# A change to a kernel

A Trainium2 kernel in Tile for eight cores. Each change is traced through the code before it is run; then its result is given, and at the end why.

## The inputs

From the reference program:

~~~python
kernel_name = 'mk_adj_resnorm_d4_adj_64_a9a1d7'
~~~

The reference program's inputs, by name, type and shape, before any split over the cores:

~~~text
x: bfloat16 [8, 2048, 64]
adj: bfloat16 [2048, 2048]
L0_gnn_embedding: bfloat16 [2048, 16]
L0_gnn_weight: bfloat16 [16, 3, 64, 64]
L0_gnn_bias: bfloat16 [16, 64]
L1_gnn_net_params: bfloat16 [8192]
L2_gnn_weight_self: bfloat16 [64, 64]
L2_gnn_weight_neighbor: bfloat16 [64, 64]
L2_gnn_bias: bfloat16 [64]
L3_gnn_weight: bfloat16 [320, 64]
L3_gnn_bias: bfloat16 [64]
~~~

## The kernel

This version passes the check below.

~~~python
import concourse.bass as bass
import concourse.tile as tile
from concourse import mybir
BF = mybir.dt.bfloat16
F32 = mybir.dt.float32
ALU = mybir.AluOpType
ACT = mybir.ActivationFunctionType
BL = (4, 4, 4, 2, 1, 1)
ET = mybir.EngineType
EPS = 1e-5
def input_shard_spec():
    return {"x": (("core_a", "core_b", "hbm"), None, None)}
def kernel(tc, ins, outs):
    nc = tc.nc
    x, adj = ins["x"], ins["adj"]
    emb, w0, b0 = ins["L0_gnn_embedding"], ins["L0_gnn_weight"], ins["L0_gnn_bias"]
    w1 = ins["L1_gnn_net_params"]
    w2s, w2n, b2 = ins["L2_gnn_weight_self"], ins["L2_gnn_weight_neighbor"], ins["L2_gnn_bias"]
    w3, b3 = ins["L3_gnn_weight"], ins["L3_gnn_bias"]
    out = outs[0]
    def bc(ap, axis, n):
        shape = list(ap.shape)
        shape.insert(axis, n)
        return ap.unsqueeze(axis).to_broadcast(shape)
    with tc.tile_pool(name="const", bufs=1) as cp, \
         tc.tile_pool(name="data", bufs=1) as dp, \
         tc.tile_pool(name="work", bufs=3) as wp, \
         tc.tile_pool(name="small", bufs=4) as sp, \
         tc.tile_pool(name="psum", bufs=1, space=bass.MemoryType.PSUM) as pp:
        def mm(o, lhsT, rhs, start):
            nc.tensor.matmul(o, lhsT, rhs, start=start, stop=True, skip_group_check=True)
        def v64(ps):
            return ps.rearrange("p (t f) -> p t f", f=64)
        def big(name):
            return pp.tile([128, 512], F32, tag="big", bufs=4, name=name)
        def wk(name, dt=F32, n=512):
            return pp.tile([128, n], dt, tag="wk", bufs=4, name=name)
        comb = cp.tile([128, 16, 128], BF, name="comb")
        W = cp.tile([128, 8, 3, 64], BF, name="W")
        Rc = cp.tile([128, 64], BF, name="Rc")
        bt = cp.tile([128, 64], BF, name="bt")
        AT = cp.tile([128, 16, 2048], BF, name="AT")
        w0v = w0.rearrange("(j h) k i o -> h k i j o", h=2)
        def loadW(k):
            for h in range(2):
                nc.sync.dma_start(W[h * 64:(h + 1) * 64, :, k, :], w0v[h][k])
        def loadA(k):
            r = slice(b0s[k] * 128, (b0s[k] + BL[k]) * 128)
            nc.sync.dma_start_transpose(AT[:, :, r], adj[r, :])
        b0s = [sum(BL[:k]) for k in range(len(BL))]
        nc.sync.dma_start(comb[:, :, 64:80], emb.rearrange("(t p) d -> p t d", p=128))
        nc.sync.dma_start(comb[:, :, 0:64], x[0].rearrange("(t p) f -> p t f", p=128))
        loadW(0)
        loadW(2)
        nc.sync.dma_start(bt[64:80, :], b0[:, :])
        loadA(0)
        loadW(1)
        for k in range(1, len(BL)):
            loadA(k)
        BD = cp.tile([128, 7, 128], BF, name="BD")
        raw = cp.tile([128, 7, 64], BF, name="raw")
        w1v = w1.rearrange("(l f g) -> f l g", l=2, f=64)
        w3v = w3.rearrange("(k i) o -> i k o", k=5)
        braw = cp.tile([128, 2, 64], BF, name="braw")
        nc.gpsimd.memset(comb[:, :, 80:128], 0.0)
        ident = cp.tile([128, 128], BF, name="ident")
        nc.vector.memset(ident[:], 0.0)
        Sel = cp.tile([128, 8, 2, 64], BF, name="Sel")
        nc.vector.memset(Sel[:], 0.0)
        SelX = cp.tile([128, 2, 64], BF, name="SelX")
        nc.vector.memset(SelX[:], 0.0)
        nc.gpsimd.affine_select(out=ident[:], in_=ident[:], compare_op=ALU.not_equal, fill=1.0,
                                base=0, pattern=[[-1, 128]], channel_multiplier=1)
        nc.gpsimd.affine_select(out=SelX[:], in_=SelX[:], compare_op=ALU.not_equal, fill=1.0, base=0,
                                pattern=[[0, 2], [-1, 64]], channel_multiplier=1)
        nc.gpsimd.affine_select(out=Sel[:], in_=Sel[:], compare_op=ALU.not_equal, fill=1.0, base=-64,
                                pattern=[[-2, 8], [-1, 2], [0, 64]], channel_multiplier=1)
        nc.vector.memset(BD[:], 0.0)
        for h in range(2):
            s = slice(h * 64, (h + 1) * 64)
            nc.sync.dma_start(BD[s, 0:2, s], w1v)
            nc.sync.dma_start(raw[s, 0, :], w2n[:, :])
            nc.sync.dma_start(raw[s, 1, :], w2s[:, :])
            nc.sync.dma_start(raw[s, 2:7, :], w3v)
        nc.sync.dma_start(braw[0:1, 0, :], b2[None, :])
        nc.sync.dma_start(braw[0:1, 1, :], b3[None, :])
        def centre(eng, dst, src, S, axis, n):
            eng.scalar_tensor_tensor(dst, bc(S, axis, 64), -1.0 / 64, src, ALU.mult, ALU.add)
        Wx = cp.tile([128, 8, 64], BF, name="Wx")
        Wm = cp.tile([128, 8, 64], BF, name="Wm")
        Wa = cp.tile([128, 8, 64], BF, name="Wa")
        Wd = wp.tile([128, 8, 64], F32, tag="Wd", bufs=1, name="Wd")
        Sw = cp.tile([128, 3, 8], F32, name="Sw")
        Sb = cp.tile([128, 1], F32, name="Sb")
        AX = mybir.AxisListType.X
        def prepRc():
            nc.vector.memset(Rc[:], 0.0)
            nc.vector.tensor_scalar(Rc[0:64, :], ident[0:64, 0:64], -1.0 / 64, None, ALU.add)
            nc.vector.tensor_reduce(Sb[64:80, :], bt[64:80, :], AX, ALU.add)
            nc.vector.scalar_tensor_tensor(Rc[64:80, :], Sb[64:80, :].to_broadcast([16, 64]), -1.0 / 64,
                                           bt[64:80, :], ALU.mult, ALU.add)
        def prepWx():
            nc.vector.tensor_tensor(Wd[:], W[:, :, 0, :], W[:, :, 2, :], ALU.subtract)
            nc.vector.tensor_reduce(Sw[:, 0, :], Wd[:], AX, ALU.add)
            centre(nc.vector, Wx[:], Wd[:], Sw[:, 0, :], 2, 8)
        def prepW(k, dst):
            nc.vector.tensor_reduce(Sw[:, k, :], W[:, :, k, :], AX, ALU.add)
            centre(nc.vector, dst[:], W[:, :, k, :], Sw[:, k, :], 2, 8)
        pre = cp.tile([128, 5, 64], F32, name="pre")
        Sp = cp.tile([128, 5], F32, name="Sp")
        Sr = cp.tile([128, 2], F32, name="Sr")
        brow = cp.tile([128, 2, 4, 64], BF, name="brow")
        ones = cp.tile([128, 128], BF, name="ones")
        eps = cp.tile([128, 1], F32, name="eps")
        nc.vector.memset(eps[:], EPS)
        def prepRest():
            eng = nc.gpsimd
            for h in range(2):
                s = slice(h * 64, (h + 1) * 64)
                eng.tensor_copy(pre[s, 0, :], raw[s, 0, :])
                eng.tensor_tensor(pre[s, 1, :], raw[s, 1, :], ident[s, s], ALU.add)
                eng.tensor_tensor(pre[s, 3, :], raw[s, 3, :], raw[s, 5, :], ALU.add)
                eng.tensor_tensor(pre[s, 4, :], raw[s, 4, :], raw[s, 6, :], ALU.add)
                eng.tensor_tensor(pre[s, 2, :], raw[s, 2, :], pre[s, 4, :], ALU.subtract)
                eng.tensor_tensor(pre[s, 2, :], pre[s, 2, :], ident[s, s], ALU.add)
                eng.tensor_tensor(pre[s, 4, :], pre[s, 4, :], pre[s, 4, :], ALU.add)
            eng.memset(brow[:], 0.0)
            eng.memset(ones[:], 0.0)
            eng.memset(ones[0:1, :], 1.0)
            nc.vector.tensor_reduce(Sp[:], pre[:], AX, ALU.add)
            nc.vector.tensor_reduce(Sr[0:1, :], braw[0:1], AX, ALU.add)
            for h in range(2):
                s = slice(h * 64, (h + 1) * 64)
                centre(nc.vector, BD[s, 2:7, s], pre[s], Sp[s], 2, 5)
            for k in range(2):
                nc.vector.scalar_tensor_tensor(brow[0:1, k], bc(Sr[0:1, k:k + 1].to_broadcast([1, 64]), 1, 4),
                                               -1.0 / 64, bc(braw[0:1, k], 1, 4), ALU.mult, ALU.add)
        E = cp.tile([128, 8, 2048], BF, name="E")
        xT2 = cp.tile([128, 2048], BF, name="xT2")
        rT = cp.tile([128, 2048], BF, name="rT")
        Ax = dp.tile([128, 16, 2, 64], BF, name="Ax")
        x1 = dp.tile([128, 16, 64], BF, name="x1")
        x2 = dp.tile([128, 16, 64], BF, name="x2")
        x3 = dp.tile([128, 16, 128], BF, name="x3")
        z = dp.tile([128, 16, 64], BF, name="z")
        u = [dp.tile([128, 16, 64], BF, name="u%d" % i) for i in range(4)]
        r3 = z
        xo = dp.tile([128, 4, 256], BF, name="xo")
        xT_2 = dp.tile([128, 16, 128], BF, name="xT_2")
        xT_3 = dp.tile([128, 2048], BF, name="xT_3")
        nc.gpsimd.memset(x3[:, :, 64:128], 0.0)
        ev = E[:, 0:4, :].rearrange("p a b -> p (a b)").rearrange("p (r q) -> p r q", r=8)
        def flat(ap):
            return ap.rearrange("p a b -> p (a b)")
        def ln_stats(ps):
            ss = sp.tile([128, 4], F32, tag="ss", name="ss")
            rs = sp.tile([128, 4], F32, tag="rs", name="rs")
            for t in range(4):
                jk = sp.tile([128, 64], BF, tag="jk", name="jk")
                nc.scalar.activation(jk[:], ps[:, t, :], ACT.Square, scale=0.125,
                                     accum_out=ss[:, t:t + 1])
            return ss, rs
        def ln_apply(ps, dst, st):
            ss, rs = st
            nc.scalar.activation(ss[:], ss[:], ACT.Sqrt, bias=eps[:])
            nc.vector.reciprocal(rs[:], ss[:])
            nc.vector.tensor_tensor(dst, ps, bc(rs[:], 2, 64), ALU.mult)
        def ln_full(y, dst):
            st = sp.tile([128, 4, 6], F32, tag="st", name="st")
            ag = sp.tile([128, 4, 2], F32, tag="ag", name="ag")
            rs = sp.tile([128, 4], F32, tag="rs", name="rs")
            for t in range(4):
                nc.vector.bn_stats(st[:, t, :], y[:, t, :])
            for t in range(4):
                nc.vector.bn_aggr(ag[:, t, :], st[:, t, :])
            nc.scalar.activation(rs[:], ag[:, :, 1], ACT.Sqrt, bias=eps[:])
            nc.vector.reciprocal(rs[:], rs[:])
            for t in range(4):
                nc.vector.tensor_scalar(dst[:, t, :], y[:, t, :], ag[:, t, 0:1], rs[:, t:t + 1],
                                        ALU.subtract, ALU.mult)
        def trblock(src, b, dstT):
            dv = wp.tile([128, 2, 128], BF, tag="xTb", name="xTb") if dstT is None else dstT[:, 2 * b:2 * b + 2, :]
            pt = wk("pt", BF, 256)
            for pr in range(2):
                t = b * 4 + pr * 2
                nc.tensor.transpose(pt[:, pr * 128:(pr + 1) * 128], flat(src[:, t:t + 2, :]), ident[:])
            nc.scalar.copy(dv[:, :, :], pt[:].rearrange("p (a q) -> p a q", q=128))
            return dv
        def projblock(dv, w, udst, b):
            pu = wk("pu")
            for pr in range(2):
                mm(pu[:, pr * 128:(pr + 1) * 128], dv[:, pr, :], BD[:, w, :], pr == 0)
            nc.scalar.copy(udst[:, b * 4:(b + 1) * 4, :], v64(pu[:, 0:256]))
        def dupT(src, n, name):
            pt = wk("pd")
            for t in range(n):
                mm(pt[:, t * 128:(t + 1) * 128], flat(src(t)), ident[:], t == 0)
            o = wp.tile([128, 512], BF, tag="dT", bufs=3, name=name)
            nc.scalar.copy(o[:, 0:n * 128], pt[:, 0:n * 128])
            return o[:, 0:n * 128]
        def newY():
            return wp.tile([128, 8, 512], BF, tag="Y", bufs=4, name="Y")
        def ymul(Y, src, T0, n, np=2):
            s = slice(T0 * 128, (T0 + n) * 128)
            q = slice((T0 % 4) * 128, (T0 % 4 + n) * 128)
            nv = 8 - np
            if np:
                nc.gpsimd.tensor_tensor(Y[:, nv:8, q], E[:, nv:8, s], bc(src, 1, np), ALU.mult)
            nc.vector.tensor_tensor(Y[:, 0:nv, q], E[:, 0:nv, s], bc(src, 1, nv), ALU.mult)
        out0 = []
        def o0(T):
            return out0[T // 8][:, (T % 8) * 64:(T % 8 + 1) * 64]
        def ymm(Y, T0, n, wt):
            for T in range(T0, T0 + n):
                for j in range(8):
                    mm(o0(T), Y[:, j, (T % 4) * 128:(T % 4 + 1) * 128], wt[:, j, :], False)
        def residual(g):
            for T in range(g * 4, g * 4 + 4):
                if T % 8 == 0:
                    out0.append(big("out0"))
                mm(o0(T), rT[:, T * 128:(T + 1) * 128], Rc[:], T % 8 == 0)
        def etr(g):
            pa = wk("pa", BF, 512)
            for t in range(4):
                nc.tensor.transpose(pa[:, t * 128:(t + 1) * 128], comb[:, g * 4 + t, :], ident[:])
            nc.scalar.copy(rT[:, g * 512:(g + 1) * 512], pa[:])
        def esel(g):
            gs = slice(g * 512, (g + 1) * 512)
            for i in (0, 1, 2, 3, -1, 4, 5, 6, 7):
                pb = wk("pe")
                mm(pb[:], flat(SelX[:]) if i < 0 else flat(Sel[:, i]), rT[:, gs], True)
                if i < 0:
                    nc.vector.tensor_copy(xT2[:, gs], pb[:])
                elif i in (2, 5):
                    nc.vector.tensor_copy(E[:, i, gs], pb[:])
                else:
                    nc.scalar.copy(E[:, i, gs], pb[:])
        def xmul(g):
            Y = newY()
            ymul(Y, xT2[:, g * 512:(g + 1) * 512], g * 4, 4)
            return Y
        def xmm(Y, g):
            residual(g)
            ymm(Y, g * 4, 4, Wx)
        def hop1(k):
            ph = wk("hop1")
            n = BL[k]
            for t in range(n):
                T = b0s[k] + t
                for m in range(16):
                    mm(ph[:, t * 64:(t + 1) * 64], AT[:, m, T * 128:(T + 1) * 128], comb[:, m, 0:64],
                       t == 0 and m == 0)
            nc.scalar.copy(Ax[:, b0s[k]:b0s[k] + n], bc(v64(ph[:, 0:n * 64]), 2, 2))
        def dup1(k, Y, np=2):
            d = dupT(lambda t: Ax[:, b0s[k] + t], BL[k], "AxT")
            ymul(Y, d, b0s[k], BL[k], np)
        hop2 = []
        def hop2pairs(k):
            lo, hi = b0s[k], b0s[k] + BL[k]
            for T in range(hi):
                hb = T // 8
                st = len(hop2) <= hb
                if st:
                    hop2.append(big("hop2"))
                for m in (range(lo, hi) if T < lo else range(hi)):
                    mm(hop2[hb][:, (T % 8) * 64:(T % 8 + 1) * 64], AT[:, m, T * 128:(T + 1) * 128],
                       Ax[:, m, 0, :], st)
                    st = False
        def dup2(g):
            AAx = wp.tile([128, 4, 2, 64], BF, tag="AAx", bufs=4, name="AAx")
            hv = v64(hop2[g // 2][:, (g % 2) * 256:(g % 2 + 1) * 256])
            nc.scalar.activation(AAx[:], bc(hv, 2, 2), ACT.Copy, scale=2.0)
            return AAx
        man = tc.manual_schedule(engines={ET.PE, ET.DVE, ET.Activation, ET.Pool})
        man.__enter__()
        prepRc()
        etr(0)
        etr(1)
        esel(0)
        prepWx()
        Yx = {0: xmul(0)}
        etr(2)
        esel(1)
        Yx[1] = xmul(1)
        xmm(Yx[0], 0)
        etr(3)
        esel(2)
        Yx[2] = xmul(2)
        xmm(Yx[1], 1)
        hop1(0)
        esel(3)
        Yx[3] = xmul(3)
        xmm(Yx[2], 2)
        hop2pairs(0)
        Y1 = {0: newY()}
        dup1(0, Y1[0])
        xmm(Yx[3], 3)
        prepW(1, Wm)
        hop1(1)
        ymm(Y1[0], 0, 4, Wm)
        Y1[1] = newY()
        dup1(1, Y1[1])
        hop2pairs(1)
        prepW(2, Wa)
        ymm(Y1[1], 4, 4, Wm)
        hop1(2)
        Y1[2] = newY()
        dup1(2, Y1[2])
        hop2pairs(2)
        hop1(3)
        Y1[3] = newY()
        dup1(3, Y1[3])
        hop2pairs(3)
        hop1(4)
        hop2pairs(4)
        hop1(5)
        hop2pairs(5)
        ORDER = [(0, 0), (0, 1), (0, 2), (0, 3), (1, 0), (1, 1), (1, 2), (2, 0), (3, 0),
                 (1, 3), (2, 1), (3, 1), (2, 2), (3, 2), (2, 3), (3, 3)]
        events = {}
        clock = [0]
        def at(i, fn):
            events.setdefault(i, []).append(fn)
        def run_events():
            for fn in events.pop(clock[0], []):
                fn()
        def hop(src, pre, post, perm=False):
            acc = [None] * 2
            cnt = [0] * 4
            def half(nb):
                return acc[nb // 2][:, (nb % 2) * 256:(nb % 2 + 1) * 256]
            for (mb, nb) in ORDER:
                run_events()
                st = False
                if acc[nb // 2] is None:
                    acc[nb // 2] = big("acc")
                    st = True
                if mb == 0 and pre is not None:
                    pre(nb, half(nb), st)
                    st = False
                for nt in range(4):
                    T = nb * 4 + nt
                    if perm:
                        cols = bass.ds(nb * 512 + nt, 128, step=4)
                    else:
                        cols = slice(T * 128, (T + 1) * 128)
                    for mt in range(4):
                        m = mb * 4 + mt
                        mm(half(nb)[:, nt * 64:(nt + 1) * 64], AT[:, m, cols], src[:, m, :], st)
                        st = False
                cnt[nb] += 1
                if cnt[nb] == 4:
                    post(nb, half(nb))
                clock[0] += 1
        def later(i, src, b, dstT, w, udst, gap=1):
            box = []
            at(i, lambda: box.append(trblock(src, b, dstT)))
            at(i + gap, lambda: projblock(box[0], w, udst, b))
        aa = [dup2(0), dup2(1)]
        d0 = dupT(lambda t: aa[0][:, t], 4, "AAT")
        Y2 = [newY()]
        ymul(Y2[0], d0, 0, 4)
        d1 = dupT(lambda t: aa[1][:, t], 4, "AAT")
        ymm(Y1[2], 8, 4, Wm)
        Y2.append(newY())
        ymul(Y2[1], d1, 4, 4)
        aa += [dup2(2), dup2(3)]
        dup1(4, Y1[3], 0)
        dup1(5, Y1[3], 0)
        ymm(Y2[0], 0, 4, Wa)
        st0 = ln_stats(v64(out0[0][:, 0:256]))
        ymm(Y1[3], 12, 4, Wm)
        def lnx(g, st):
            ln_apply(v64(out0[g // 2][:, (g % 2) * 256:(g % 2 + 1) * 256]), x1[:, g * 4:(g + 1) * 4, :], st)
        def stats(g):
            return ln_stats(v64(out0[g // 2][:, (g % 2) * 256:(g % 2 + 1) * 256]))
        d2 = dupT(lambda t: aa[2][:, t], 4, "AAT")
        Y2.append(newY())
        ymul(Y2[2], d2, 8, 4, 1)
        lnx(0, st0)
        ymm(Y2[1], 4, 4, Wa)
        st1 = stats(1)
        d3 = dupT(lambda t: aa[3][:, t], 4, "AAT")
        Y2.append(newY())
        ymul(Y2[3], d3, 12, 4, 1)
        lnx(1, st1)
        projblock(trblock(x1, 0, None), 0, u[0], 0)
        ymm(Y2[2], 8, 4, Wa)
        st2 = stats(2)
        lnx(2, st2)
        dv1 = trblock(x1, 1, None)
        def blk3():
            ymm(Y2[3], 12, 4, Wa)
            lnx(3, stats(3))
        at(1, lambda: projblock(dv1, 0, u[0], 1))
        at(2, blk3)
        later(4, x1, 2, None, 0, u[0])
        later(6, x1, 3, None, 0, u[0])
        prepRest()
        def post1a(nb, ps):
            nc.scalar.activation(z[:, nb * 4:(nb + 1) * 4, :], v64(ps), ACT.Relu)
            later(clock[0] + 3, z, nb, None, 1, u[1])
        hop(u[0], None, post1a)
        def post1b(nb, ps):
            y = wp.tile([128, 4, 64], F32, tag="y", name="y")
            nc.vector.scalar_tensor_tensor(y[:], v64(ps), 0.0, x1[:, nb * 4:(nb + 1) * 4, :],
                                           ALU.max, ALU.add)
            ln_full(y, x2[:, nb * 4:(nb + 1) * 4, :])
            later(clock[0] + 6, x2, nb, xT_2, 2, u[2])
        hop(u[1], None, post1b)
        def pre2(nb, ps, st):
            mm(ps, ones[:], flat(brow[:, 0]), st)
        def post2(nb, ps):
            for pr in range(2):
                mm(ps[:, pr * 128:(pr + 1) * 128], xT_2[:, 2 * nb + pr, :], BD[:, 3, :], False)
            st = ln_stats(v64(ps))
            ln_apply(v64(ps), x3[:, nb * 4:(nb + 1) * 4, 0:64], st)
            def tr3():
                pt = wk("pt", BF, 512)
                for t in range(4):
                    nc.tensor.transpose(pt[:, t * 128:(t + 1) * 128], x3[:, nb * 4 + t, :], ident[:])
                nc.vector.tensor_copy(xT_3[:, nb * 512:(nb + 1) * 512], pt[:])
            def pj3():
                pu = wk("pu")
                for t in range(4):
                    mm(pu[:, t * 64:(t + 1) * 64], xT_3[:, nb * 512 + t * 128:nb * 512 + (t + 1) * 128],
                       BD[:, 6, 0:64], t == 0)
                nc.scalar.copy(u[3][:, nb * 4:(nb + 1) * 4, :], v64(pu[:, 0:256]))
            at(clock[0] + 5, tr3)
            at(clock[0] + 6, pj3)
        hop(u[2], pre2, post2)
        def post3a(nb, ps):
            for t in range(4):
                mm(ps[:, t * 64:(t + 1) * 64], xT_3[:, nb * 512 + t * 128:nb * 512 + (t + 1) * 128],
                   BD[:, 5, 0:64], False)
            nc.scalar.copy(r3[:, nb * 4:(nb + 1) * 4, :], v64(ps))
        hop(u[3], None, post3a)
        def pre3(nb, ps, st):
            mm(ps, ones[:], flat(brow[:, 1]), st)
            for t in range(4):
                mm(ps[:, t * 64:(t + 1) * 64], xT_3[:, bass.ds(nb * 512 + t, 128, step=4)], BD[:, 4, 0:64], False)
        def post3b(nb, ps):
            st = ln_stats(v64(ps))
            ln_apply(v64(ps), v64(xo[:, nb, :]), st)
        hop(r3, pre3, post3b, perm=True)
        man.__exit__(None, None, None)
        with tc.collective(replica_groups=[list(range(8))], shared_outs=[ev], sems=4) as cc:
            for b in range(4):
                s = slice(b * 256, (b + 1) * 256)
                cc.remote_dma_broadcast_einops(ev[:, :, s], xo[:, b, :],
                                               remote_sem=cc.sems[b], repeat="R p f -> S p R f")
            for b in range(4):
                s = slice(b * 256, (b + 1) * 256)
                cc.wait_inc(cc.sems[b], 16, acquire=[ev[:, :, s]])
                o = out[:, b * 512:(b + 1) * 512, :].rearrange("r (p j) f -> p r (j f)", j=4)
                nc.sync.dma_start(o, ev[:, :, s])
~~~

## The check

Each version is built for the chip and then run in the instruction-level simulator with its race detector on. The run must end, and the outputs must be finite and agree with the reference within bounds. A version can fail by a data race, a semaphore race, a deadlock, NaN or inf, wrong values, a read of memory that it has not written, or a refusal by the build. The simulator fills memory that was never written with NaN and refuses most reads of bytes that still belong to an earlier tile. Tile gives a tile its slot at its first write; tiles of one tag take their slots in the order in which the code first writes them, while other ready work may be reordered; a deadlock over slots is found when the kernel is built.

## Change 1, to the kernel above

~~~diff
--- before.py
+++ after.py
@@ -32,14 +32,17 @@
         def v64(ps):
             return ps.rearrange("p (t f) -> p t f", f=64)
         def big(name):
-            return pp.tile([128, 512], F32, tag="big", bufs=4, name=name)
+            return pp.tile([128, 512], F32, tag="big", bufs=5, name=name)
         def wk(name, dt=F32, n=512):
-            return pp.tile([128, n], dt, tag="wk", bufs=4, name=name)
-        comb = cp.tile([128, 16, 128], BF, name="comb")
+            return pp.tile([128, n], dt, tag="wk", bufs=3, name=name)
+        xn = cp.tile([128, 16, 64], BF, name="xn")
         W = cp.tile([128, 8, 3, 64], BF, name="W")
-        Rc = cp.tile([128, 64], BF, name="Rc")
-        bt = cp.tile([128, 64], BF, name="bt")
+        Rx = cp.tile([128, 64], BF, name="Rx")
+        Re = cp.tile([128, 64], BF, name="Re")
+        bt = cp.tile([16, 64], BF, name="bt")
         AT = cp.tile([128, 16, 2048], BF, name="AT")
+        xT2 = cp.tile([128, 2048], BF, name="xT2")
+        eT = cp.tile([128, 2048], BF, name="eT")
         w0v = w0.rearrange("(j h) k i o -> h k i j o", h=2)
         def loadW(k):
             for h in range(2):
@@ -48,12 +51,19 @@
             r = slice(b0s[k] * 128, (b0s[k] + BL[k]) * 128)
             nc.sync.dma_start_transpose(AT[:, :, r], adj[r, :])
         b0s = [sum(BL[:k]) for k in range(len(BL))]
-        nc.sync.dma_start(comb[:, :, 64:80], emb.rearrange("(t p) d -> p t d", p=128))
-        nc.sync.dma_start(comb[:, :, 0:64], x[0].rearrange("(t p) f -> p t f", p=128))
+        warm = cp.tile([128, 128], BF, name="warm")
+        nc.vector.memset(warm[:], 0.0)
+        nc.vector.memset(eT[:, 0:1024], 0.0)
+        nc.gpsimd.memset(eT[:, 1024:2048], 0.0)
+        for h in range(2):
+            nc.sync.dma_start_transpose(xT2[h * 64:(h + 1) * 64, :], x[0])
+            if h == 0:
+                nc.sync.dma_start_transpose(eT[0:16, :], emb[:, :])
         loadW(0)
         loadW(2)
-        nc.sync.dma_start(bt[64:80, :], b0[:, :])
+        nc.sync.dma_start(bt[:], b0[:, :])
         loadA(0)
+        nc.sync.dma_start(xn[:], x[0].rearrange("(t p) f -> p t f", p=128))
         loadW(1)
         for k in range(1, len(BL)):
             loadA(k)
@@ -62,18 +72,17 @@
         w1v = w1.rearrange("(l f g) -> f l g", l=2, f=64)
         w3v = w3.rearrange("(k i) o -> i k o", k=5)
         braw = cp.tile([128, 2, 64], BF, name="braw")
-        nc.gpsimd.memset(comb[:, :, 80:128], 0.0)
         ident = cp.tile([128, 128], BF, name="ident")
         nc.vector.memset(ident[:], 0.0)
         Sel = cp.tile([128, 8, 2, 64], BF, name="Sel")
         nc.vector.memset(Sel[:], 0.0)
-        SelX = cp.tile([128, 2, 64], BF, name="SelX")
-        nc.vector.memset(SelX[:], 0.0)
+        eps = cp.tile([128, 1], F32, name="eps")
+        nc.vector.memset(eps[:], EPS)
+        wsq = cp.tile([128, 1], F32, name="wsq")
+        nc.scalar.activation(wsq[:], eps[:], ACT.Sqrt)
         nc.gpsimd.affine_select(out=ident[:], in_=ident[:], compare_op=ALU.not_equal, fill=1.0,
                                 base=0, pattern=[[-1, 128]], channel_multiplier=1)
-        nc.gpsimd.affine_select(out=SelX[:], in_=SelX[:], compare_op=ALU.not_equal, fill=1.0, base=0,
-                                pattern=[[0, 2], [-1, 64]], channel_multiplier=1)
-        nc.gpsimd.affine_select(out=Sel[:], in_=Sel[:], compare_op=ALU.not_equal, fill=1.0, base=-64,
+        nc.gpsimd.affine_select(out=Sel[:], in_=Sel[:], compare_op=ALU.not_equal, fill=1.0, base=0,
                                 pattern=[[-2, 8], [-1, 2], [0, 64]], channel_multiplier=1)
         nc.vector.memset(BD[:], 0.0)
         for h in range(2):
@@ -93,12 +102,13 @@
         Sw = cp.tile([128, 3, 8], F32, name="Sw")
         Sb = cp.tile([128, 1], F32, name="Sb")
         AX = mybir.AxisListType.X
-        def prepRc():
-            nc.vector.memset(Rc[:], 0.0)
-            nc.vector.tensor_scalar(Rc[0:64, :], ident[0:64, 0:64], -1.0 / 64, None, ALU.add)
-            nc.vector.tensor_reduce(Sb[64:80, :], bt[64:80, :], AX, ALU.add)
-            nc.vector.scalar_tensor_tensor(Rc[64:80, :], Sb[64:80, :].to_broadcast([16, 64]), -1.0 / 64,
-                                           bt[64:80, :], ALU.mult, ALU.add)
+        def prepR():
+            nc.vector.memset(Rx[:], 0.0)
+            nc.vector.memset(Re[:], 0.0)
+            nc.vector.tensor_scalar(Rx[0:64, :], ident[0:64, 0:64], -1.0 / 64, None, ALU.add)
+            nc.vector.tensor_reduce(Sb[0:16, :], bt[:], AX, ALU.add)
+            nc.vector.scalar_tensor_tensor(Re[0:16, :], Sb[0:16, :].to_broadcast([16, 64]), -1.0 / 64,
+                                           bt[:], ALU.mult, ALU.add)
         def prepWx():
             nc.vector.tensor_tensor(Wd[:], W[:, :, 0, :], W[:, :, 2, :], ALU.subtract)
             nc.vector.tensor_reduce(Sw[:, 0, :], Wd[:], AX, ALU.add)
@@ -111,8 +121,6 @@
         Sr = cp.tile([128, 2], F32, name="Sr")
         brow = cp.tile([128, 2, 4, 64], BF, name="brow")
         ones = cp.tile([128, 128], BF, name="ones")
-        eps = cp.tile([128, 1], F32, name="eps")
-        nc.vector.memset(eps[:], EPS)
         def prepRest():
             eng = nc.gpsimd
             for h in range(2):
@@ -136,8 +144,6 @@
                 nc.vector.scalar_tensor_tensor(brow[0:1, k], bc(Sr[0:1, k:k + 1].to_broadcast([1, 64]), 1, 4),
                                                -1.0 / 64, bc(braw[0:1, k], 1, 4), ALU.mult, ALU.add)
         E = cp.tile([128, 8, 2048], BF, name="E")
-        xT2 = cp.tile([128, 2048], BF, name="xT2")
-        rT = cp.tile([128, 2048], BF, name="rT")
         Ax = dp.tile([128, 16, 2, 64], BF, name="Ax")
         x1 = dp.tile([128, 16, 64], BF, name="x1")
         x2 = dp.tile([128, 16, 64], BF, name="x2")
@@ -175,9 +181,15 @@
                 nc.vector.bn_aggr(ag[:, t, :], st[:, t, :])
             nc.scalar.activation(rs[:], ag[:, :, 1], ACT.Sqrt, bias=eps[:])
             nc.vector.reciprocal(rs[:], rs[:])
-            for t in range(4):
-                nc.vector.tensor_scalar(dst[:, t, :], y[:, t, :], ag[:, t, 0:1], rs[:, t:t + 1],
-                                        ALU.subtract, ALU.mult)
+            nm = sp.tile([128, 4], F32, tag="nm", name="nm")
+            nc.vector.scalar_tensor_tensor(nm[:], ag[:, :, 0], -1.0, rs[:], ALU.mult, ALU.mult)
+            for t in (0, 1):
+                nc.scalar.activation(dst[:, t, :], y[:, t, :], ACT.Identity,
+                                     scale=rs[:, t:t + 1], bias=nm[:, t:t + 1])
+            nc.gpsimd.tensor_scalar(dst[:, 2, :], y[:, 2, :], ag[:, 2, 0:1], rs[:, 2:3],
+                                    ALU.subtract, ALU.mult)
+            nc.vector.tensor_scalar(dst[:, 3, :], y[:, 3, :], ag[:, 3, 0:1], rs[:, 3:4],
+                                    ALU.subtract, ALU.mult)
         def trblock(src, b, dstT):
             dv = wp.tile([128, 2, 128], BF, tag="xTb", name="xTb") if dstT is None else dstT[:, 2 * b:2 * b + 2, :]
             pt = wk("pt", BF, 256)
@@ -195,126 +207,127 @@
             pt = wk("pd")
             for t in range(n):
                 mm(pt[:, t * 128:(t + 1) * 128], flat(src(t)), ident[:], t == 0)
-            o = wp.tile([128, 512], BF, tag="dT", bufs=3, name=name)
+            o = wp.tile([128, 512], BF, tag="dT", bufs=4, name=name)
             nc.scalar.copy(o[:, 0:n * 128], pt[:, 0:n * 128])
             return o[:, 0:n * 128]
         def newY():
             return wp.tile([128, 8, 512], BF, tag="Y", bufs=4, name="Y")
-        def ymul(Y, src, T0, n, np=2):
+        def ymul(Y, src, T0, n, cuts=((0, 2, 1), (2, 8, 0))):
             s = slice(T0 * 128, (T0 + n) * 128)
             q = slice((T0 % 4) * 128, (T0 % 4 + n) * 128)
-            nv = 8 - np
-            if np:
-                nc.gpsimd.tensor_tensor(Y[:, nv:8, q], E[:, nv:8, s], bc(src, 1, np), ALU.mult)
-            nc.vector.tensor_tensor(Y[:, 0:nv, q], E[:, 0:nv, s], bc(src, 1, nv), ALU.mult)
+            for (lo, hi, pool) in cuts:
+                eng = nc.gpsimd if pool else nc.vector
+                eng.tensor_tensor(Y[:, lo:hi, q], E[:, lo:hi, s], bc(src, 1, hi - lo), ALU.mult)
         out0 = []
+        def o0g(g):
+            return out0[g % 2][:, (g // 2) * 256:(g // 2 + 1) * 256]
         def o0(T):
-            return out0[T // 8][:, (T % 8) * 64:(T % 8 + 1) * 64]
+            return o0g(T // 4)[:, (T % 4) * 64:(T % 4 + 1) * 64]
         def ymm(Y, T0, n, wt):
             for T in range(T0, T0 + n):
                 for j in range(8):
                     mm(o0(T), Y[:, j, (T % 4) * 128:(T % 4 + 1) * 128], wt[:, j, :], False)
-        def residual(g):
-            for T in range(g * 4, g * 4 + 4):
-                if T % 8 == 0:
-                    out0.append(big("out0"))
-                mm(o0(T), rT[:, T * 128:(T + 1) * 128], Rc[:], T % 8 == 0)
-        def etr(g):
-            pa = wk("pa", BF, 512)
-            for t in range(4):
-                nc.tensor.transpose(pa[:, t * 128:(t + 1) * 128], comb[:, g * 4 + t, :], ident[:])
-            nc.scalar.copy(rT[:, g * 512:(g + 1) * 512], pa[:])
-        def esel(g):
+        def xmm(Y, T):
+            st = T in (0, 4)
+            if st:
+                out0.append(big("out0"))
+            mm(o0(T), xT2[:, T * 128:(T + 1) * 128], Rx[:], st)
+            mm(o0(T), eT[:, T * 128:(T + 1) * 128], Re[:], False)
+            ymm(Y, T, 1, Wx)
+        def egroup(g, fill):
             gs = slice(g * 512, (g + 1) * 512)
-            for i in (0, 1, 2, 3, -1, 4, 5, 6, 7):
-                pb = wk("pe")
-                mm(pb[:], flat(SelX[:]) if i < 0 else flat(Sel[:, i]), rT[:, gs], True)
-                if i < 0:
-                    nc.vector.tensor_copy(xT2[:, gs], pb[:])
-                elif i in (2, 5):
-                    nc.vector.tensor_copy(E[:, i, gs], pb[:])
+            xs = xT2[:, gs]
+            Y = newY()
+            for j in range(8):
+                pb = big("pe") if j % 4 == 3 else wk("pe")
+                mm(pb[:], flat(Sel[:, j]), eT[:, gs], True)
+                if j in (3, 6):
+                    nc.vector.tensor_copy(E[:, j, gs], pb[:])
                 else:
-                    nc.scalar.copy(E[:, i, gs], pb[:])
-        def xmul(g):
-            Y = newY()
-            ymul(Y, xT2[:, g * 512:(g + 1) * 512], g * 4, 4)
+                    nc.scalar.copy(E[:, j, gs], pb[:])
+                if j == 1:
+                    ymul(Y, xs, g * 4, 4, ((0, 1, 1), (1, 2, 1)))
+                if j in (3, 6, 7):
+                    lo, hi = {3: (2, 4), 6: (4, 6), 7: (6, 8)}[j]
+                    ymul(Y, xs, g * 4, 4, ((lo, hi, 0),))
+                if j % 2 == 1 and fill:
+                    fill.pop(0)()
             return Y
-        def xmm(Y, g):
-            residual(g)
-            ymm(Y, g * 4, 4, Wx)
         def hop1(k):
             ph = wk("hop1")
             n = BL[k]
             for t in range(n):
                 T = b0s[k] + t
                 for m in range(16):
-                    mm(ph[:, t * 64:(t + 1) * 64], AT[:, m, T * 128:(T + 1) * 128], comb[:, m, 0:64],
+                    mm(ph[:, t * 64:(t + 1) * 64], AT[:, m, T * 128:(T + 1) * 128], xn[:, m, :],
                        t == 0 and m == 0)
             nc.scalar.copy(Ax[:, b0s[k]:b0s[k] + n], bc(v64(ph[:, 0:n * 64]), 2, 2))
-        def dup1(k, Y, np=2):
+        def dup1(k, Y, cuts=((0, 2, 1), (2, 8, 0))):
             d = dupT(lambda t: Ax[:, b0s[k] + t], BL[k], "AxT")
-            ymul(Y, d, b0s[k], BL[k], np)
+            ymul(Y, d, b0s[k], BL[k], cuts)
         hop2 = []
-        def hop2pairs(k):
-            lo, hi = b0s[k], b0s[k] + BL[k]
-            for T in range(hi):
-                hb = T // 8
-                st = len(hop2) <= hb
-                if st:
-                    hop2.append(big("hop2"))
-                for m in (range(lo, hi) if T < lo else range(hi)):
-                    mm(hop2[hb][:, (T % 8) * 64:(T % 8 + 1) * 64], AT[:, m, T * 128:(T + 1) * 128],
-                       Ax[:, m, 0, :], st)
-                    st = False
-        def dup2(g):
+        def h2(T, ms):
+            hb = T // 8
+            st = len(hop2) <= hb
+            if st:
+                hop2.append(big("hop2"))
+            for m in ms:
+                mm(hop2[hb][:, (T % 8) * 64:(T % 8 + 1) * 64], AT[:, m, T * 128:(T + 1) * 128],
+                   Ax[:, m, 0, :], st)
+                st = False
+        def hop2old(k):
+            for T in range(b0s[k], b0s[k] + BL[k] if k else 0):
+                h2(T, range(b0s[k]))
+        def hop2new(k):
+            for T in range(b0s[k] + BL[k]):
+                h2(T, range(b0s[k], b0s[k] + BL[k]))
+        def AAxT(g):
             AAx = wp.tile([128, 4, 2, 64], BF, tag="AAx", bufs=4, name="AAx")
             hv = v64(hop2[g // 2][:, (g % 2) * 256:(g % 2 + 1) * 256])
             nc.scalar.activation(AAx[:], bc(hv, 2, 2), ACT.Copy, scale=2.0)
             return AAx
         man = tc.manual_schedule(engines={ET.PE, ET.DVE, ET.Activation, ET.Pool})
         man.__enter__()
-        prepRc()
-        etr(0)
-        etr(1)
-        esel(0)
+        pw = wk("warm")
+        for i in range(30):
+            mm(pw[:, 0:128], warm[:], warm[:], i == 0)
+        Yx = [egroup(0, [])]
+        prepR()
         prepWx()
-        Yx = {0: xmul(0)}
-        etr(2)
-        esel(1)
-        Yx[1] = xmul(1)
-        xmm(Yx[0], 0)
-        etr(3)
-        esel(2)
-        Yx[2] = xmul(2)
-        xmm(Yx[1], 1)
-        hop1(0)
-        esel(3)
-        Yx[3] = xmul(3)
-        xmm(Yx[2], 2)
-        hop2pairs(0)
-        Y1 = {0: newY()}
-        dup1(0, Y1[0])
-        xmm(Yx[3], 3)
+        def fills(g):
+            return [lambda T=T: xmm(Yx[g], T) for T in range(g * 4, g * 4 + 4)]
+        Yx.append(egroup(1, fills(0)))
+        Yx.append(egroup(2, fills(1)))
+        Yx.append(egroup(3, fills(2)))
+        Y1 = []
+        def block(k, mid, np=None):
+            hop1(k)
+            hop2old(k)
+            for fn in mid:
+                fn()
+            if k < 4:
+                Y1.append(newY())
+            if k < 3:
+                dup1(k, Y1[k])
+            else:
+                dup1(k, Y1[3], ((0, 8, 0),))
+            hop2new(k)
+        f3 = fills(3)
+        block(0, f3[0:2])
+        f3[2]()
+        f3[3]()
         prepW(1, Wm)
-        hop1(1)
         ymm(Y1[0], 0, 4, Wm)
-        Y1[1] = newY()
-        dup1(1, Y1[1])
-        hop2pairs(1)
+        block(1, [])
         prepW(2, Wa)
         ymm(Y1[1], 4, 4, Wm)
-        hop1(2)
-        Y1[2] = newY()
-        dup1(2, Y1[2])
-        hop2pairs(2)
-        hop1(3)
-        Y1[3] = newY()
-        dup1(3, Y1[3])
-        hop2pairs(3)
-        hop1(4)
-        hop2pairs(4)
-        hop1(5)
-        hop2pairs(5)
+        block(2, [])
+        ymm(Y1[2], 8, 2, Wm)
+        block(3, [])
+        ymm(Y1[2], 10, 2, Wm)
+        block(4, [])
+        ymm(Y1[3], 12, 2, Wm)
+        block(5, [])
         ORDER = [(0, 0), (0, 1), (0, 2), (0, 3), (1, 0), (1, 1), (1, 2), (2, 0), (3, 0),
                  (1, 3), (2, 1), (3, 1), (2, 2), (3, 2), (2, 3), (3, 3)]
         events = {}
@@ -325,15 +338,15 @@
             for fn in events.pop(clock[0], []):
                 fn()
         def hop(src, pre, post, perm=False):
-            acc = [None] * 2
+            acc = [None] * 4
             cnt = [0] * 4
             def half(nb):
-                return acc[nb // 2][:, (nb % 2) * 256:(nb % 2 + 1) * 256]
+                return acc[nb][:, 0:256]
             for (mb, nb) in ORDER:
                 run_events()
                 st = False
-                if acc[nb // 2] is None:
-                    acc[nb // 2] = big("acc")
+                if acc[nb] is None:
+                    acc[nb] = big("acc")
                     st = True
                 if mb == 0 and pre is not None:
                     pre(nb, half(nb), st)
@@ -356,45 +369,48 @@
             box = []
             at(i, lambda: box.append(trblock(src, b, dstT)))
             at(i + gap, lambda: projblock(box[0], w, udst, b))
-        aa = [dup2(0), dup2(1)]
-        d0 = dupT(lambda t: aa[0][:, t], 4, "AAT")
-        Y2 = [newY()]
-        ymul(Y2[0], d0, 0, 4)
-        d1 = dupT(lambda t: aa[1][:, t], 4, "AAT")
-        ymm(Y1[2], 8, 4, Wm)
-        Y2.append(newY())
-        ymul(Y2[1], d1, 4, 4)
-        aa += [dup2(2), dup2(3)]
-        dup1(4, Y1[3], 0)
-        dup1(5, Y1[3], 0)
+        Y2, dT2 = [], []
+        def d2(aa):
+            dT2.append(dupT(lambda t: aa[:, t], 4, "AAT"))
+        def y2(g, cuts=((0, 2, 1), (2, 8, 0))):
+            Y2.append(newY())
+            ymul(Y2[g], dT2[g], g * 4, 4, cuts)
+        def lnx(g, st):
+            ln_apply(v64(o0g(g)), x1[:, g * 4:(g + 1) * 4, :], st)
+        def stats(g):
+            return ln_stats(v64(o0g(g)))
+        one = ((0, 1, 1), (1, 8, 0))
+        a0 = AAxT(0)
+        d2(a0)
+        a1 = AAxT(1)
+        a2 = AAxT(2)
+        d2(a1)
+        a3 = AAxT(3)
+        ymm(Y1[3], 14, 2, Wm)
+        d2(a2)
+        d2(a3)
+        y2(0)
+        y2(1)
+        y2(2, one)
         ymm(Y2[0], 0, 4, Wa)
-        st0 = ln_stats(v64(out0[0][:, 0:256]))
-        ymm(Y1[3], 12, 4, Wm)
-        def lnx(g, st):
-            ln_apply(v64(out0[g // 2][:, (g % 2) * 256:(g % 2 + 1) * 256]), x1[:, g * 4:(g + 1) * 4, :], st)
-        def stats(g):
-            return ln_stats(v64(out0[g // 2][:, (g % 2) * 256:(g % 2 + 1) * 256]))
-        d2 = dupT(lambda t: aa[2][:, t], 4, "AAT")
-        Y2.append(newY())
-        ymul(Y2[2], d2, 8, 4, 1)
+        st0 = stats(0)
         lnx(0, st0)
+        y2(3, one)
         ymm(Y2[1], 4, 4, Wa)
         st1 = stats(1)
-        d3 = dupT(lambda t: aa[3][:, t], 4, "AAT")
-        Y2.append(newY())
-        ymul(Y2[3], d3, 12, 4, 1)
         lnx(1, st1)
-        projblock(trblock(x1, 0, None), 0, u[0], 0)
+        b0v = trblock(x1, 0, None)
         ymm(Y2[2], 8, 4, Wa)
+        projblock(b0v, 0, u[0], 0)
         st2 = stats(2)
         lnx(2, st2)
-        dv1 = trblock(x1, 1, None)
+        b1v = trblock(x1, 1, None)
         def blk3():
             ymm(Y2[3], 12, 4, Wa)
             lnx(3, stats(3))
-        at(1, lambda: projblock(dv1, 0, u[0], 1))
-        at(2, blk3)
-        later(4, x1, 2, None, 0, u[0])
+        at(0, lambda: projblock(b1v, 0, u[0], 1))
+        at(1, blk3)
+        later(3, x1, 2, None, 0, u[0])
         later(6, x1, 3, None, 0, u[0])
         prepRest()
         def post1a(nb, ps):
~~~

### Trace

1. Hunks in order.
   - Tags: `big` 4→5 banks, `wk` 4→3.
   - `comb` (x and emb together) becomes `xn`, `xT2`, `eT`; `Rc` becomes `Rx`/`Re`; `bt` moves to partitions 0-15.
   - Loads: `warm`, two `eT` memsets, three transposing DMAs, `xn` later.
   - `SelX` is dropped, `Sel` base is 0, `eps` is earlier, `wsq` is new.
   - `prepR` replaces `prepRc`; `xT2` and `rT` are removed lower down.
   - `ln_full` is split over ACT, Pool and DVE with `nm`.
   - `dT` 3→4; `ymul` takes `cuts`; `o0g` maps groups to `out0[g % 2]`; `xmm` per T; `egroup`; hop 2 split into old/new.
   - The schedule is rewritten; `hop` uses four `acc` banks; event indices move.

2. PSUM space: 5 + 3 = 8 tiles of 2 KiB, exactly the eight banks. SBUF: `comb` 4096 B gives way to `xn` 2048; `rT` 4096 to `eT` 4096; `SelX` 256 to `warm` 256; one more `dT` slot adds 1024; `nm`, `wsq`, `Rx`/`Re` add a few hundred. Net growth is below zero.

3. Transposing loads. `dma_start_transpose(xT2[h * 64:(h + 1) * 64, :], x[0])` turns [2048, 64] into [64, 2048]; for `emb`, [2048, 16] into [16, 2048]. Can these be refused? The destination is SBUF and the queue is SP. The dtype is 2-byte, since the passing code moved the same inputs through SP into BF tiles without a cast. Output rows are 64 and 16, multiples of 16. The free dims 64 and 16 are under 128; the Trainium skill's DMA page says software can fall back to a rearranged pattern there. By element that is 131072 / 16 = 8192 descriptors per engine, far below 65,535. Two streams in flight would corrupt, but all transposes here are issued from SP, one stream. The builder's exact test on narrow sources is not printed, so a little doubt remains.

4. Is `eT` fully written? Both memsets cover columns 0:1024 and 1024:2048 on all 128 partitions, then the DMA overwrites rows 0-15; Tile orders the overlapping write. Rows 16-127 stay zero. `xT2` gets rows 0-63 and 64-127, so K=128 matmuls read no NaN.

5. Selection: with base 0, `Sel[p, j, s, :]` is 1 where p = 2j + s, and emb column 2j + s sits in row p. So `E[s*64+f, j]` is emb[2j+s], matching `"(j h) k i o -> h k i j o"`. `Rx` has rows 64-127 zero, so x is not counted twice. `Re[0:16]` uses `Sb[0:16]` and `bt[:]`, all starting at partition 0. `prepR` and `prepWx` are issued before the first fill in `egroup(1, fills(0))`.

6. `egroup` coverage: j=1 multiplies slices 0 and 1 on Pool (both SBUF, after their ACT copies); j=3 gives 2:4; j=6 gives 4:6; j=7 gives 6:8. All eight are written, each after its copy of E. Fills run at j=1,3,5,7, four per group; `Yx[g]` is looked up at call time, and `Yx[0]` exists when `egroup(1)` calls it.

7. `out0`: T=0 starts bank 0, T=4 starts bank 1 and appends the second tile. T=8 goes to `out0[0][:, 256:320]` with start False. T=0's start cleared the bits of the whole 2 KiB bank, so the first write there overwrites. T=12 does the same in bank 1. `stats(0)` on ACT while PE works on group 2 shares a bank; Tile's bank tracking serializes that pair.

8. Hop 2: k=0 old is `range(0, 0)`, new is T 0-3 with m 0-3. k=1 old: T 4-7, m 0-3; new: T 0-7, m 4-7. k=2 old: T=8 opens `hop2[1]` with start on m=0. k=5 old: T=15, m 0-14; new: T 0-15, m=15. Every (T, m) pair appears once, and `hop1(k)` writes its Ax blocks before they are read.

9. Can `big` run dry? Sequence: two `pe`, `out0[0]`, two `pe`, `out0[1]`, four `pe`, `hop2[0]`, `hop2[1]`. At peak two `out0`, two `hop2` and one spare: five. `hop2` is last read by `AAxT(3)`. `out0[0]` is last read in `lnx(2)`, before `hop(u[0])`; `out0[1]` lives to `blk3` at event 1. Three accumulators fit beside both `out0`; `acc[3]` takes the slot `lnx(2)` frees. The next hop's `acc[0]` takes `out0[1]`'s slot, the following ones take slots of `post1a` calls already issued. Each release precedes its request in the manual order, so no cycle forms.

10. `Y`, four slots: `Y1[0]` needs `Yx[0]`, consumed in `egroup(1)`; `Y1[3]` needs `Yx[3]`, consumed by `f3[3]`. `Y2[2]` needs `Y1[2]`, whose halves ran at T=8 and T=10; `Y2[3]` needs `Y1[3]`, whose `ymm(Y1[3], 14, 2, Wm)` precedes it. `Y1[3]` columns 0:256 are written in block 3, 256:384 in block 4, 384:512 in block 5; T 12-13 are read after block 4 and T 14-15 after block 5. `dT`: four AAT tiles stand before `y2(0)`, which is exactly four slots; with the old three this would have stuck. `AAx` has four as well.

11. `wk` with three slots: each `pe`, `pd`, `pt`, `pu` is copied out in the lines right after its matmuls. `pw` is never read, so only PE holds it, and `warm` is memset before its use.

12. `ln_full`: `nm` = -mean·rs, and `Identity` with scale `rs` and bias `nm` gives (y - mean)·rs. Pool's share reads `y`, an SBUF tile, not PSUM. Slices 0, 1, 2, 3 are all covered.

13. Events: `u[0]` block 0 before the hop, block 1 at 0 (used at index 4), block 2 transposed at 3, projected at 4 (used at 7). Block 3: x1 from `blk3` at 1, transposed at 6, projected at 7, used at 8. `pre2` and `pre3` start only their own bank now, and later matmuls add.

14. Weighing: nothing found fails. The riskiest new access is the narrow transpose into `xT2` and `eT`; the single SP stream and the memsets of `eT` close corruption and unwritten rows, and only a builder refusal of that shape stays open. The forecast is a pass.

Verdict before the run: it passes the check (chance of passing: 80 in 100).

### Result

The version passed the check.

## Why change 1 passed

A near version read memory that it had not written, or went out of bounds:

~~~text
concourse.bass_interp.WorkerFailure: Worker process crashed during simulation: 1 (exit code 1), 2 (exit code 1), 3 (exit code 1), 4 (exit code 1), 5 (exit code 1), 6 (exit code 1), 7 (exit code 1), 8 (exit code 1)
Worker 1 raised RuntimeError: Attempt to read data for psum tensor hop2_540 (id: 37) accessed memory that's potentially conflicting with
- pe_390 (line 35, id: 27)
(The other workers' errors are in this exception's `raised`, and on stderr.)
~~~

From that version to this one:

~~~diff
--- before.py
+++ after.py
@@ -277,5 +277,5 @@
                 st = False
         def hop2old(k):
-            for T in range(b0s[k], b0s[k] + BL[k]):
+            for T in range(b0s[k], b0s[k] + BL[k] if k else 0):
                 h2(T, range(b0s[k]))
         def hop2new(k):
~~~

The nearest danger is the start flag of the first hop-2 accumulator. `h2` takes it from `st = len(hop2) <= hb`, creates the tile, and spends the flag only inside `for m in ms`. An empty `ms` therefore creates the tile and loses the flag.

In the near version `hop2old(0)` ran `range(b0s[k], b0s[k] + BL[k])`, T = 0 to 3, each with `range(b0s[k])` = `range(0)`. T=0 appended `hop2[0]` and issued no matmul. `hop2new(0)` then found `len(hop2)` = 1, so its first write had `start` False. The slot of tag `big` had last held one of `egroup`'s `big("pe")` tiles, and accumulating there reads those bytes: the message names `hop2_540` against `pe_390`.

With `if k else 0` the range is empty at k=0. `hop2new(0)` opens `hop2[0]` at T=0, m=0 with start True. `hop2[1]` is opened by `hop2old(2)` at T=8, where `range(8)` is not empty.

The rule is in the Trainium skill's PSUM page: a matmul without `first_mm` adds where the written bit is set. The pe matmul set those bits, so a chip would likely add stale data too (not run). The kernel before the change was safe because `hop2pairs` never gave an opening T an empty m range.

The trace in hindsight. Step 8 decides it: "k=0 old is `range(0, 0)`". It counts every (T, m) pair but never says that an empty `ms` would lose the start flag of `hop2[0]`, so the real risk is closed only in effect.

Step 10's "with the old three this would have stuck" is a guess: the fourth ACT copy would wait for `y2(0)` on Pool and DVE, and the printed lines show nothing in `y2(0)` that needs that copy (not run).

The pass settles step 3's open doubt: the builder takes the narrow `dma_start_transpose` of `x[0]` and `emb`. The recounted numbers hold: 131072 / 16 = 8192, 5 + 3 = 8 banks, and the T and m ranges of step 8.

To carry over. When an accumulation loop is split in two and the start flag is decided where the PSUM tile is created, check on the first trip that the call which creates the tile also issues a matmul, since an empty inner range loses the flag.
